# A change to a kernel

A Trainium2 kernel in raw Bass for eight cores. Each change is traced through the code before it is run; then its result is given, and at the end why.

## The kernel

This version passes the check below. Parts that the changes do not touch are left out, as marked.

~~~python
from contextlib import ExitStack
import numpy as np
import concourse.bass as bass
from concourse import mybir
F32 = mybir.dt.float32
F32R = mybir.dt.float32r
ALU = mybir.AluOpType
ACT = mybir.ActivationFunctionType
AX = mybir.AxisListType
P = 128
CORES, N, D = 8, 256, 128
T = N // P
E, F = 8, 512
FC = F // P
R = D // 2
L = 4
HEADS = 16
HD = D // HEADS
TAPS, PAD = 5, 2
J = 4
STEPS = E * FC
W1SETS = 3
SLOTS = 5
# ... lines 24 to 28 left out
LAG = 2
# ... lines 30 to 35 left out
LAST_K = 2
class Cols:
    def __init__(self, *parts):
        self.at, self.n = {}, 0
        for name, width in parts:
            self.at[name] = slice(self.n, self.n + width)
# ... lines 42 to 49 stand in the diff
TERN = Cols(("w12", 2 * F), ("h1", FC * F), ("h2", FC * F), ("w3", FC * D))
TERN_CUTS = TERN["w3"].start // TERN_CUT
TERN_READY = {n: TERN[n].stop // TERN_CUT for n in ("w12", "h1", "h2")}
LATE = Cols(("c1_w", J * TAPS), ("c2_w", J * TAPS), ("c1_b", J), ("c2_b", 1), ("f_b1", FC), ("w1_s", FC), ("w2_s", FC),
            ("h1_s", FC), ("h2_s", FC), ("gain", L + 1), ("shift", L + 1), ("bq", L), ("swap", P), ("head", HEADS),
            ("head21", HEADS), ("headmask", D), ("cos_t", T * D), ("sin_t", T * D), ("cosF", N), ("sinF", N),
            ("ln2_g", D), ("ln2_b", D), ("w3_s", D))
ATT = Cols(*[(f"{i}{w}", n) for i in range(L) for w, n in (("kv", 2 * D), ("q", D), ("qsw", D))], ("f_w1", F), ("f_w2", F))
ROWS = Cols(("kv", L * 2 * D), ("f_b2", D))
class Steps:
    def __init__(self, sem, *steps):
        self.sem, self.first, self.count, self.n = sem, {}, dict(steps), 0
        for name, count in steps:
            assert name not in self.first
            self.first[name] = self.n
            self.n += count
    def after(self, name, k=0):
        return self.first[name] + k + 1
def abreast(names):
    return [(n, t) for n in names for t in range(T)]
def in_turn(names):
    return [(n, t) for t in range(T) for n in names]
def staggered(names):
    return sorted(((n, t) for n in names for t in range(T)), key=lambda x: names.index(x[0]) + 1.5 * x[1])
def norm_steps(before=(), ends=("apply",), order=abreast):
# ... lines 75 to 79 left out
def build(nc, a, out):
    ctx = ExitStack()
    with ctx:
        def sb(name, shape, dt=F32):
            return ctx.enter_context(nc.sbuf_tensor(name, shape, dt))
        def sem(name):
            return ctx.enter_context(nc.semaphore(name))
        bank = [ctx.enter_context(nc.psum_tensor(f"bank{i}", [P, 512], F32)) for i in range(8)]
        first = sb("first", [P, FIRST.n])
        second = sb("second", [P, SECOND.n])
# ... lines 90 to 95 left out
        ident = second[:, SECOND["ident"]]
        x_t = second[:, SECOND["x_t"]].rearrange("p (t d) -> p t d", t=T)
        def col(name, k=0):
            at = LATE[name].start + k
            return late[:, at:at + 1]
        def tokens(v):
            return v.rearrange("p (t d) -> p t d", t=T)
        def tile(t):
            return slice(t * P, (t + 1) * P)
        mean_of = sb("mean_of", [P, P])
        minus_half = sb("minus_half", [P, 2 * T])
        ones = sb("ones", [P, P])
        centred = sb("centred", [P, P])
        warm = sb("warm", [P, 4])
        offset = sb("offset", [P, 1])
        st = {eps: sb(f"st{n}", [P, T, 9]) for n, eps in enumerate((1e-5, 1e-12))}
        mv = sb("mv", [P, 2, T])
        rs = sb("rs", [P, T])
        hF = sb("hF", [P, N])
        q_t = sb("q_t", [P, T, D])
        k_sb = hF[:].rearrange("p (t d) -> p t d", t=T)
        ssq = sb("ssq", [P, 2, T])
        rn = sb("rn", [P, 2, T])
        kv_t = sb("kv_t", [P, T, D])
        sum_t = sb("sum_t", [P, T, D])
        x1_t = sb("x1_t", [P, T, D])
        x1F = sb("x1F", [P, N])
        x1hi = sb("x1hi", [P, N], F32R)
        x1lo = sb("x1lo", [P, N], F32R)
# ... lines 125 to 132 left out
        both = sb("both", [P, T, E])
# ... lines 134 to 137 left out
        w1hi = sb("w1hi", [P, W1SETS, 2 * F], F32R)
        w1lo = sb("w1lo", [P, W1SETS, 2 * F], F32R)
# ... lines 140 to 142 left out
        sq = p[:, 1, 0:2].rearrange("p n (t d) -> p n t d", t=T)
# ... lines 144 to 153 left out
        def in_slots(slot, *shape):
            at, size = slot * EXPERT.n, int(np.prod(shape))
# ... lines 156 to 174 left out
        qp = kv_t[:].rearrange("p t d -> p (t d)")
# ... lines 176 to 178 left out
        hAhi, hAlo, hBhi, hBlo = (v[:, n].rearrange("p (c w) -> p c w", c=FC) for n in range(2) for v in (w1hi, w1lo))
# ... lines 180 to 185 left out
        expert_got = [sem(f"expert_got{e}") for e in range(E)]
        first_w2_got = sem("first_w2_got")
        tern_got, late_got, att_got, rows_got = sem("tern_got"), sem("late_got"), sem("att_got"), sem("rows_got")
        out_put = sem("out_put")
        w3_scaled = sem("w3_scaled")
        set_pool = Steps(sem("set_pool"), *[(name, 1) for name in ("mean_of", "half", "eps0", "eps1", "eps2", "eps3", "eps4", "eps5", "ones", "pads", "x2pad", "warm",
# ... lines 192 to 202 stand in the diff
        route_vec = Steps(sem("route_vec"), ("stats", T), ("aggr", T), ("norm", T), ("best", T), ("which", T),
                          ("less", 1), ("whichf", 1), ("first", T), ("apart", T), ("both", T), ("twice", T), ("weight", 1),
                          ("acc", 1))
        route_pool = Steps(sem("route_pool"), ("rstd", 1))
        moe_gate, moe_up, moe_gelu, moe_p = sem("moe_gate"), sem("moe_up"), sem("moe_gelu"), sem("moe_p")
        moe_y, moe_acc = sem("moe_y"), sem("moe_acc")
        diags = sem("diags")
        x2_vec = Steps(sem("x2_vec"), *norm_steps())
        x2_pool = Steps(sem("x2_pool"), ("rstd", 1), ("x2b", 1))
        tern_hi, tern_lo = sem("tern_hi"), sem("tern_lo")
        pool2 = [at for j in GELU_ORDER for at in POOL2.get(j, ())]
        conv_pe = Steps(sem("conv_pe"), ("T", T), ("tap1", len(C1_PE)), ("sum", T), *handed_pe(0))
        conv_act = Steps(sem("conv_act"), ("x2F", T), ("tap", TAPS),
                         *[x for j in GELU_ORDER for x in ((f"gelu{j}", 1), *((f"tap{at}", 1) for at in POOL2.get(j, ())))],
                         *handed_act(0))
        conv_vec = Steps(sem("conv_vec"), ("tap1", TAPS), ("q_bias", 1), ("tap2", len(VEC2)), ("both", 1), ("q_bias_sw", 1),
                         *norm_steps(before=("sum",), ends=("apply", "kv"), order=staggered))
        conv_pool = Steps(sem("conv_pool"), ("tap1", TAPS - 1), ("tap2", len(pool2) - 1), ("rstd", T))
        att_pe = [Steps(sem(f"att_pe{i}"), ("q", T), ("kmean", 1), ("kvm", 1), ("den", T), ("o0", 1), ("h_t0", 1), ("o1", 1),
                        ("h_t1", 1), *handed_pe(i + 1)) for i in range(L)]
        att_act = [Steps(sem(f"att_act{i}"), ("q0", 1), ("qsw0", 1), ("q1", 1), ("qp1", 1), ("qsw1", 1), ("hF0", 1), ("hF1", 1),
                         *handed_act(i + 1)) for i in range(L)]
        att_vec = [Steps(sem(f"att_vec{i}"), ("k0", 3), ("k1", 3), ("kmh", 1), ("q0", 2), ("qc1", 1), ("kvm", 1), ("qs1", 1),
                         ("den", 1), ("z", 1), *norm_steps(before=("oz", "sum"), order=staggered,
                                                           ends=("apply", "kv") if i + 1 < L else ("apply",))) for i in range(L)]
        att_pool = [Steps(sem(f"att_pool{i}"), ("kr0", 1), ("qp0", 1), ("rstd", T)) for i in range(L)]
        ffn_pe = Steps(sem("ffn_pe"), ("up", T * FC), ("down", T), ("T", T))
        ffn_act = Steps(sem("ffn_act"), ("gelu", T * FC))
# ... lines 231 to 233 left out
        ffn_vec = Steps(sem("ffn_vec"), *[(f"{n}{t}", 1) for n, t in ffn_order])
        ffn_pool = Steps(sem("ffn_pool"), ("irstd", T), ("orstd", T))
        ter_pe = Steps(sem("ter_pe"), ("gu", FC), ("h1", FC), ("h2", FC), ("y", T))
        behind = [(n, c) for c in range(FC + 1) for n, c in ((0, c), (1, c - 1)) if 0 <= c < FC]
        ter_act = Steps(sem("ter_act"), ("x3hi", T), *[(("silu", "hAhi")[n] + str(c), 1) for n, c in behind], ("h1", FC), ("h2", FC))
        ter_vec = Steps(sem("ter_vec"), ("x3lo", T), *[(("h", "hAlo")[n] + str(c), 1) for n, c in behind],
                        *[(f"{n}{c}", 1) for c in range(FC) for n in ("hBhi", "hBlo")], *norm_steps(order=in_turn))
        ter_pool = Steps(sem("ter_pool"), ("rstd", T))
        block = ctx.enter_context(nc.Block())
        def norm_parts(dve, steps, src, eps, ready=None, tag=""):
            def stats(t):
                if ready:
                    ready(t)
                nc.vector.bn_stats(st[eps][:, t, 0:6], src[t]).then_inc(steps.sem, 1)
            def aggr(t):
                dve.wait_ge(steps.sem, steps.after(f"{tag}stats{t}"))
                dve.wait_ge(set_pool.sem, set_pool.after("eps3"))
                nc.vector.bn_aggr(mv[:, :, t], st[eps][:, t, :]).then_inc(steps.sem, 1)
            return {tag + "stats": stats, tag + "aggr": aggr}
        def norm_apply(dve, steps, src, dst, power, t, tag=""):
            dve.wait_ge(power.sem, power.after(tag + "rstd", min(t, power.count[tag + "rstd"] - 1)))
            nc.vector.tensor_scalar(dst[:, t, :], src[t], mv[:, 0, t:t + 1], rs[:, t:t + 1], ALU.subtract, ALU.mult).then_inc(steps.sem, 1)
        def normalise(dve, steps, src, dst, eps, power, before=(), ready=None, then=None, order=abreast):
# ... lines 257 to 259 left out
            for t in range(T):
                norm_apply(dve, steps, src, dst, power, t)
                if then:
                    then(t)
        def norm_power(pool, steps, vec, tag=""):
            n = T // steps.count[tag + "rstd"]
            for t in range(0, T, n):
                pool.wait_ge(vec.sem, vec.after(f"{tag}aggr{t + n - 1}"))
                nc.gpsimd.tensor_tensor(rs[:, t:t + n], mv[:, 1, t:t + n], minus_half[:, 0:n], ALU.pow).then_inc(steps.sem, 1)
        def turn(pe, steps, src, dst, vec, name="apply", warm=None):
            for t in range(T):
                pe.wait_ge(vec.sem, vec.after(f"{name}{t}"))
                nc.tensor.transpose(dst[t][:, tile(t)], src[:, t, :], ident).then_inc(steps.sem, 1)
                if warm is not None and t < T - 1:
                    stay_warm(warm, 1)
        def hi_products(dst, whi, wlo, xhi, start):
            nc.tensor.matmul(dst, whi, xhi, start=start, stop=False)
            nc.tensor.matmul(dst, wlo, xhi, start=False, stop=False)
        def lo_product(dst, whi, xlo, stop):
            return nc.tensor.matmul(dst, whi, xlo, start=False, stop=stop)
# ... lines 280 to 286 stand in the diff
        y_bank[E - 1][T - 1] = route_bank[:, 0:D]
        turn_bank = [bank[4], bank[3]]
        sum_turned = [bank[4][:, 0:P], bank[3][:, N:N + P]]
        kv_w_bank, q_bias_bank = [bank[5]] + [bank[6]] * (L - 1), bank[2]
        conv_bank, c2_bank, vec_bank = [bank[5], bank[0]], bank[6:8], bank[1]
        kv_bank, q_bank, small_bank, kvm_bank = bank[0:2], [bank[2], bank[7]], bank[5], bank[6]
        o_bank, h_bank = q_bank, turn_bank
        kmean, den = small_bank[:, 0:1], small_bank[:, 32:32 + T * HEADS]
        up1_bank, down_bank = [bank[i] for i in (0, 1, 2, 7, 4, 3)], bank[5:7]
        tgate_bank, tup_bank = [bank[i] for i in (0, 1, 5, 3)], [bank[i] for i in (2, 7, 6, 4)]
        h1_bank, h2_bank, ty_bank = [bank[i] for i in (0, 2, 1, 7)], [bank[i] for i in (5, 6, 3, 4)], [bank[0], bank[2]]
        fw1, fw2 = att_w[:, ATT["f_w1"]], att_w[:, ATT["f_w2"]].rearrange("p (c d) -> p c d", c=FC)
        w3 = tern[:, TERN["w3"]].rearrange("p (c d) -> p c d", c=FC)
        def tern_cut(n):
            return slice(n * TERN_CUT, (n + 1) * TERN_CUT)
        def tw(v, name, k, c):
            at = TERN[name].start + k * F + c * P
            return v[:, at:at + P]
        @block.sync
        def _(sp):
            sp.dma_start(first[:], a["first"]).then_inc(first_got, 16)
            sp.dma_start(second[:], a["second"]).then_inc(second_got, 16)
# ... lines 309 to 318 left out
            sp.dma_start(att_w[:], a["att_w"]).then_inc(att_got, 16)
            sp.dma_start(tern[:], a["tern"]).then_inc(tern_got, 16)
            for t in range(T):
                sp.wait_ge(ter_vec.sem, ter_vec.after(f"apply{t}"))
                sp.dma_start(out[tile(t), :], o_t[:, t, :]).then_inc(out_put, 16)
# ... lines 324 to 347 stand in the diff
                    pe.wait_ge(moe_acc, T * (ADDED.index(FREED[e]) + 1))
                if s == FC * (E - 1):
                    pe.wait_ge(route_vec.sem, route_vec.after("acc"))
                if s == 0:
                    pe.wait_ge(first_w2_got, 16)
                pe.wait_ge(moe_p, s + 1)
                at = EXPERT["w2"].start + j * D
                apart = e == E - 1
                for t in range(T):
                    mm = nc.tensor.matmul(y_bank[e][t], p[:, e % 2, j, tile(t)], expert[:, e % SLOTS, at:at + D],
                                          start=(j == 0 and (t == 0 or apart)), stop=(j == FC - 1 and (t == T - 1 or apart)))
                    if j == FC - 1:
                        mm.then_inc(moe_y, 1)
            def route_h():
                pe.wait_ge(router_got, 16)
                pe.wait_ge(set_pool.sem, set_pool.after("ones"))
                pe.wait_ge(mix_act.sem, mix_act.after("x1F", T - 1))
                for t in range(T):
                    nc.tensor.matmul(route_bank[:, t * R:(t + 1) * R], ones[0:1, :], router[0:1, ROUTER["br1"]],
                                     start=(t == 0), stop=False)
                for t in range(T):
                    mm = nc.tensor.matmul(route_bank[:, t * R:(t + 1) * R], x1F[:, tile(t)], router[:, ROUTER["wr1"]],
                                          start=False, stop=(t == T - 1))
                mm.then_inc(route_pe.sem, 1)
            def route_turn():
                for t in range(T):
                    pe.wait_ge(route_vec.sem, route_vec.after("norm", t))
                    mm = nc.tensor.transpose(route_bank[0:R, N + t * P:N + (t + 1) * P], hn[:, t, :], ident)
                mm.then_inc(route_pe.sem, 1)
            def route_logits():
# ... lines 378 to 381 left out
                for t in range(T):
                    mm = nc.tensor.matmul(route_bank[:, t * E:(t + 1) * E], hT[:, tile(t)], router[0:R, ROUTER["wr2"]],
                                          start=False, stop=(t == T - 1))
                mm.then_inc(route_pe.sem, 1)
            def route_weights():
                pe.wait_ge(route_vec.sem, route_vec.after("weight"))
                for t in range(T):
                    mm = nc.tensor.transpose(route_bank[0:E, N + t * P:N + (t + 1) * P], wts[:, t, :], ident)
                mm.then_inc(route_pe.sem, 1)
            def route_bias():
                pe.wait_ge(route_act.sem, route_act.after("wT"))
                for t in range(T):
                    mm = nc.tensor.matmul(route_bank[:, tile(t)], wT[:, tile(t)], router[0:E, ROUTER["e_b2"]], start=True, stop=True)
# ... lines 395 to 427 stand in the diff
                down(s)
            def kv_weights(i):
                pe.wait_ge(set_pool.sem, set_pool.after("centred"))
                pe.wait_ge(kv_scaled, 2 * i + 1)
                nc.tensor.matmul(kv_w_bank[i][:, 0:2 * D], centred[:], gain_w[:, i, :], start=True, stop=True)
# ... lines 433 to 435 left out
            def early_kv(i, m, act, vec, between=None):
                for t in range(T):
                    pe.wait_ge(vec.sem, vec.after(f"sum{t}"))
                    nc.tensor.transpose(sum_turned[t], sum_t[:, t, :], ident).then_inc(m.sem, 1)
# ... lines 440 to 461 left out
            pe.wait_ge(set_pool.sem, set_pool.after("x2pad"))
            for n in range(len(C1_PE)):
                for k in range(TAPS):
                    mm = nc.tensor.matmul(conv_bank[n][:, 0:N], diag1[:, n * TAPS + k, :], x2F[:, k:k + N],
                                          start=(k == 0), stop=(k == TAPS - 1))
                mm.then_inc(conv_pe.sem, 1)
# ... lines 468 to 477 left out
            pe.wait_ge(conv_vec.sem, conv_vec.after("both"))
# ... lines 479 to 484 left out
            for i in range(L):
# ... lines 486 to 488 left out
                for t in range(T):
                    pe.wait_ge(was_act.sem, was_act.after(f"nF{t}"))
                    for n in range(2):
                        mm = nc.tensor.matmul(q_bank[t][:, tile(n)], q_w[:, i, tile(n)], nF[:, tile(t)], start=True, stop=True)
                    mm.then_inc(m.sem, 1)
                    pe.wait_ge(was_act.sem, was_act.after(f"k{t}"))
                    mm = nc.tensor.matmul(kmean, kg[:, t, :], mean_of[:, 0:1], start=(t == 0), stop=(t == T - 1))
# ... lines 496 to 537 left out
            for t in range(T):
                nc.tensor.matmul(down_bank[t][:, 0:D], hF[:, tile(t)], ident, start=False, stop=False)
                for c in range(FC):
                    pe.wait_ge(ffn_act.sem, ffn_act.after("gelu", t * FC + c))
                    mm = nc.tensor.matmul(down_bank[t][:, 0:D], ffh[:, c, tile(t)], fw2[:, c, :], start=False, stop=(c == FC - 1))
                mm.then_inc(ffn_pe.sem, 1)
# ... lines 544 to 548 left out
            for c in range(FC):
                gate, up = tgate_bank[c][:, 0:N], tup_bank[c][:, 0:N]
# ... lines 551 to 554 left out
                lo_product(up, tw(thi, "w12", 1, c), x3lo[:], True).then_inc(ter_pe.sem, 1)
            for name, dst, hi, lo, got, n in (("h1", h1_bank, hAhi, hAlo, (ter_act, "hAhi"), "hAlo"),
                                              ("h2", h2_bank, hBhi, hBlo, (ter_vec, "hBhi"), "hBlo")):
                pe.wait_ge(tern_lo, TERN_READY[name])
                for k in range(FC - LAST_K):
# ... lines 560 to 565 left out
                    for c in range(FC):
                        lo_product(dst[c][:, 0:N], tw(thi, name, k, c), lo[:, k, :], False)
                for c in range(FC):
                    for k in range(FC - LAST_K, FC):
                        if c == 0:
                            pe.wait_ge(ter_vec.sem, ter_vec.after(f"{n}{k}"))
                        hi_products(dst[c][:, 0:N], tw(thi, name, k, c), tw(tlo, name, k, c), hi[:, k, :], False)
                        mm = lo_product(dst[c][:, 0:N], tw(thi, name, k, c), lo[:, k, :], k == FC - 1)
                    mm.then_inc(ter_pe.sem, 1)
                if name == "h1":
                    for t in range(T):
                        pe.wait_ge(ter_act.sem, ter_act.after("h1", t))
                        nc.tensor.matmul(ty_bank[t][:, 0:D], ident, x3_t[:, t, :], start=True, stop=False)
            pe.wait_ge(w3_scaled, 1)
            for t in range(T):
                for k in range(FC):
                    pe.wait_ge(ter_act.sem, ter_act.after("h2", k))
                    mm = nc.tensor.matmul(ty_bank[t][:, 0:D], h2[:, k, tile(t)], w3[:, k, :], start=False, stop=(k == FC - 1))
                mm.then_inc(ter_pe.sem, 1)
        @block.scalar
# ... lines 586 to 599 stand in the diff
                    act.wait_ge((moe_gate, moe_up)[part], FC * (e - W1SETS + 1))
                half = slice(F, 2 * F) if part == 0 else slice(0, F)
                nc.scalar.copy(w1hi[:, e % W1SETS, half], expert[:, e % SLOTS, EXPERT["w1"]][:, half]).then_inc(w1_hi, 1)
            split_w1(0, 0)
            split_w1(0, 1)
            for t in range(T):
                act.wait_ge(mix_pe.sem, mix_pe.after("T", t))
                nc.scalar.copy(x1hi[:, tile(t)], x1_bank[t][:, tile(t)]).then_inc(mix_act.sem, 1)
            for t in range(T):
                act.wait_ge(mix_vec.sem, mix_vec.after("x1lo", t))
                nc.scalar.copy(x1F[:, tile(t)], x1_bank[t][:, tile(t)]).then_inc(mix_act.sem, 1)
# ... lines 611 to 619 left out
            def route_wT():
                act.wait_ge(route_pe.sem, route_pe.after("wT"))
                nc.scalar.copy(wT[:], route_bank[0:E, N:2 * N]).then_inc(route_act.sem, 1)
            def split_tern(n):
                act.wait_ge(tern_got, 16)
                nc.scalar.copy(thi[:, tern_cut(n)], tern[:, tern_cut(n)]).then_inc(tern_hi, 1)
            def scaled_kv(i):
# ... lines 627 to 629 left out
                for dst, by in ((gain_w, "gain"), (shift_w, "shift")):
                    nc.scalar.mul(dst[:, i, :], att_w[:, ATT[f"{i}kv"]], col(by, i)).then_inc(kv_scaled, 1)
            def scaled_q(i):
                at = slice(ATT[f"{i}q"].start, ATT[f"{i}qsw"].stop)
                nc.scalar.mul(q_w[:, i, :], att_w[:, at], col("gain", i)).then_inc(q_scaled, 1)
            aside = {9: route_gelu, 15: route_lead, 20: route_wT, **{25 + i: lambda i=i: scaled_kv(i) for i in range(L)},
                     29: lambda: scaled_q(0)}
            for s in range(STEPS):
# ... lines 638 to 640 left out
                act.wait_ge(moe_gate, s + 1)
                if s >= 2:
                    act.wait_ge(moe_p, s - 1)
                at = ROUTER["e_b1"].start + e * 2 * FC + FC + j
                nc.scalar.activation(g[:, s % 2, :], gate_bank[s % 2][:, 0:N], ACT.Gelu_apprx_tanh,
                                     bias=router[:, at:at + 1]).then_inc(moe_gelu, 1)
# ... lines 647 to 650 left out
            act.wait_ge(set_pool.sem, set_pool.after("warm"))
# ... lines 652 to 676 left out
                act.wait_ge(conv_pe.sem, conv_pe.after("T", t))
# ... lines 678 to 684 left out
            for j in GELU_ORDER:
# ... lines 686 to 691 left out
                src = c1F[:, j, inner] if j == C1_POOL else (conv_bank[C1_PE.index(j)] if j in C1_PE else vec_bank)[:, 0:N]
                nc.scalar.activation(c1F[:, j, inner], src, ACT.Gelu, bias=col("c1_b", j)).then_inc(conv_act.sem, 1)
                for at in POOL2.get(j, ()):
                    act.wait_ge(conv_act.sem, conv_act.after(f"gelu{at[0]}"))
                    nc.scalar.mul(tap2[pool2.index(at)], c1F[:, at[0], at[1]:at[1] + N],
                                  col("c2_w", at[0] * TAPS + at[1])).then_inc(conv_act.sem, 1)
# ... lines 698 to 701 left out
            act.wait_ge(set_pool.sem, set_pool.after("offset"))
# ... lines 703 to 719 left out
            for n in range(T * FC):
                t, c = divmod(n, FC)
                act.wait_ge(ffn_pe.sem, ffn_pe.after("up", n))
# ... lines 723 to 725 left out
            for t in range(T):
                act.wait_ge(ffn_pe.sem, ffn_pe.after("T", t))
                nc.scalar.copy(x3hi[:, tile(t)], turn_bank[t][:, tile(t)]).then_inc(ter_act.sem, 1)
            for n, c in behind:
# ... lines 730 to 734 left out
                else:
                    act.wait_ge(ter_vec.sem, ter_vec.after(f"h{c}"))
                    nc.scalar.copy(hAhi[:, c, :], ffh[:, c, :]).then_inc(ter_act.sem, 1)
            nc.scalar.activation(warm[:, 3:4], warm[:, 0:1], ACT.Gelu)
            for name, scale, src in (("h1", "h1_s", h1_bank), ("h2", "h2_s", h2_bank)):
                for c in range(FC):
                    act.wait_ge(ter_pe.sem, ter_pe.after(name, c))
                    if name == "h2":
                        act.wait_ge(ter_vec.sem, ter_vec.after(f"hBlo{c}"))
                    nc.scalar.activation(h2[:, c, :], src[c][:, 0:N], ACT.Gelu, scale=col(scale, c)).then_inc(ter_act.sem, 1)
# ... lines 745 to 767 stand in the diff
            def summed(t):
                dve.wait_ge(m.sem, m.after(f"sum{t}"))
            def split_first(part):
                dve.wait_ge(w1_hi, part + 1)
                half = slice(F, 2 * F) if part == 0 else slice(0, F)
                nc.vector.tensor_tensor(w1lo[:, 0, half], expert[:, 0, EXPERT["w1"]][:, half], w1hi[:, 0, half].bitcast(F32),
# ... lines 774 to 787 stand in the diff
            logits = [route_bank[:, t * E:(t + 1) * E] for t in range(T)]
            first_of = [route_bank[:, (T + t) * E:(T + t + 1) * E] for t in range(T)]
            def after(name, k=0):
                dve.wait_ge(route_vec.sem, route_vec.after(name, k))
            def route_hidden():
                dve.wait_ge(route_pe.sem, route_pe.after("h"))
                for t in range(T):
                    nc.vector.bn_stats(rst[:, t, 0:6], hidden[t]).then_inc(route_vec.sem, 1)
                dve.wait_ge(set_pool.sem, set_pool.after("eps5"))
# ... lines 797 to 799 left out
            def route_norm():
                dve.wait_ge(route_pool.sem, route_pool.after("rstd"))
                for t in range(T):
                    nc.vector.tensor_scalar(hn[:, t, :], hidden[t], rmv[:, 0, t:t + 1], rrs[:, t:t + 1],
                                            ALU.subtract, ALU.mult).then_inc(route_vec.sem, 1)
# ... lines 805 to 825 left out
            def route_weights():
                dve.wait_ge(route_act.sem, route_act.after("lead"))
                for t in range(T):
                    after("both", t)
                    nc.vector.scalar_tensor_tensor(out=twice[:, t, :], in0=apart[:, t, :], scalar=lead[:, t:t + 1], in1=both[:, t, :],
                                                   op0=ALU.mult, op1=ALU.add).then_inc(route_vec.sem, 1)
                after("twice", T - 1)
                nc.vector.tensor_scalar(wts[:], twice[:], 0.5, None, ALU.mult).then_inc(route_vec.sem, 1)
# ... lines 834 to 848 left out
            def add(e):
                for t in range(T):
                    add_tile(e, t)
            def kv_bias(i):
                dve.wait_ge(rows_got, 16)
                dve.wait_ge(kv_scaled, 2 * i + 2)
                at = ROWS["kv"].start + i * 2 * D
# ... lines 856 to 867 left out
            aside = {2: [route_hidden], 5: [route_norm], 12: [route_best], 13: [route_which], 14: [route_first], 15: [route_second], 17: [route_weights],
# ... lines 869 to 872 left out
            for s in range(STEPS):
# ... lines 874 to 878 left out
                at = ROUTER["e_b1"].start + e * 2 * FC + j
# ... lines 880 to 905 left out
            at = LATE["bq"].start
# ... lines 907 to 923 left out
            def kv_scaled_by(i, m, pe):
                def kv(t):
                    dve.wait_ge(pe.sem, pe.after("kv", t))
# ... lines 927 to 937 left out
            for i in range(L):
# ... lines 939 to 947 left out
                def turned_q(t, part):
                    dst, src, at, by = ((qc, qg, "q", "cosF"), (qs, qsg, "qsw", "sinF"))[part]
# ... lines 950 to 988 left out
                dve.wait_ge(ffn_pe.sem, ffn_pe.after("down", t))
# ... lines 990 to 993 left out
            def with_shift(t):
# ... lines 995 to 998 left out
                nc.vector.scalar_tensor_tensor(out=sums[t], in0=xhat[:, t, :], scalar=rs[:, t:t + 1], in1=x2b_t[:, t, :],
                                               op0=ALU.mult, op1=ALU.add).then_inc(m.sem, 1)
# ... lines 1001 to 1014 left out
            for n, c in behind:
                if n == 0:
                    dve.wait_ge(ter_act.sem, ter_act.after(f"silu{c}"))
                    nc.vector.scalar_tensor_tensor(out=ffh[:, c, :], in0=tup_bank[c][:, 0:N], scalar=col("w2_s", c), in1=u[:, c % 2, :],
                                                   op0=ALU.mult, op1=ALU.mult).then_inc(m.sem, 1)
# ... lines 1020 to 1024 left out
            nc.vector.tensor_tensor(w3, w3, late[:, LATE["w3_s"]].unsqueeze(1).to_broadcast([P, FC, D]), ALU.mult).then_inc(w3_scaled, 1)
# ... lines 1026 to 1032 left out
            normalise(dve, m, [ty_bank[t][:, 0:D] for t in range(T)], o_t, 1e-5, ter_pool, (), last_sum, order=in_turn)
        @block.gpsimd
        def _(pool):
            nc.gpsimd.memset(mean_of[:], 1.0 / N).then_inc(set_pool.sem, 1)
            nc.gpsimd.memset(minus_half[:], -0.5).then_inc(set_pool.sem, 1)
            for stats, m2 in ((st[1e-5], 1e-5 * D), (st[1e-12], 1e-12 * D), (rstat[0], 1e-6 * R)):
                nc.gpsimd.memset(stats[:, :, 6:8], 0.0).then_inc(set_pool.sem, 1)
                nc.gpsimd.memset(stats[:, :, 8:9], m2).then_inc(set_pool.sem, 1)
            nc.gpsimd.memset(ones[:], 1.0).then_inc(set_pool.sem, 1)
            nc.gpsimd.memset(c1F[:], 0.0).then_inc(set_pool.sem, 1)
            nc.gpsimd.memset(x2F[:], 0.0).then_inc(set_pool.sem, 1)
            nc.gpsimd.memset(warm[:], 0.0).then_inc(set_pool.sem, 1)
# ... lines 1045 to 1052 stand in the diff
                nc.gpsimd.tensor_tensor(w1lo[:, e % W1SETS, half], expert[:, e % SLOTS, EXPERT["w1"]][:, half],
                                        w1hi[:, e % W1SETS, half].bitcast(F32), ALU.subtract).then_inc(w1_lo, 1)
            norm_power(pool, mix_pool, mix_vec)
            pool.wait_ge(mix_vec.sem, mix_vec.after(f"apply{T - 1}"))
            for e in range(1, E):
                if e == 2:
                    pool.wait_ge(route_vec.sem, route_vec.after("aggr", T - 1))
                    nc.gpsimd.tensor_tensor(rstat[2][:], rstat[1][:, 1, :], minus_half[:, 0:T], ALU.pow).then_inc(route_pool.sem, 1)
                if e == 6:
                    pool.wait_ge(second_got, 16)
                    nc.gpsimd.tensor_scalar(centred[:], ident, 1.0 / D, None, ALU.subtract).then_inc(set_pool.sem, 1)
# ... lines 1064 to 1067 left out
            for k in range(1, TAPS):
# ... lines 1069 to 1071 left out
                nc.gpsimd.tensor_tensor(c1, tap[:, 0, :] if k == 1 else c1, tap[:, k, :], ALU.add).then_inc(conv_pool.sem, 1)
            for n in range(1, len(pool2)):
# ... lines 1074 to 1076 left out
                nc.gpsimd.tensor_tensor(c2P[:], tap2[0] if n == 1 else c2P[:], tap2[n], ALU.add).then_inc(conv_pool.sem, 1)
            norm_power(pool, conv_pool, conv_vec)
            nc.gpsimd.tensor_tensor(x2b_t[:], x2_t[:], late[:, LATE["ln2_b"]].unsqueeze(1).to_broadcast([P, T, D]),
                                    ALU.add).then_inc(x2_pool.sem, 1)
            for i in range(L):
                act, m = att_act[i], att_pool[i]
                pool.wait_ge(att_vec[i].sem, att_vec[i].after("k0", 2))
                nc.gpsimd.tensor_tensor(kr0[:], kc[:, 0, :], ks[:, 0, :], ALU.add).then_inc(m.sem, 1)
                pool.wait_ge(act.sem, act.after("q0"))
                nc.gpsimd.tensor_scalar(qp[:, tile(0)], qg[:, tile(0)], 0.21, None, ALU.add).then_inc(m.sem, 1)
# ... lines 1087 to 1104 left out
def by_tile(x):
    return x.reshape(-1, P, x.shape[-1]).transpose(1, 0, 2).reshape(P, -1)
def packed(cols, parts):
    m = np.concatenate([np.asarray(parts[n], np.float32).reshape(P, -1) for n in cols.at], axis=1)
    assert m.shape == (P, cols.n)
    return np.ascontiguousarray(m)
def kernel(**inputs):
# ... lines 1112 to 1122 left out
    shared = {
# ... lines 1124 to 1130 left out
        "tern": packed(TERN, {
            "w12": np.concatenate([v["L1_ffn_w1_w"].T, v["L1_ffn_w2_w"].T], axis=1), "h1": by_tile(v["L1_ffn_h1_w"].T),
            "h2": by_tile(v["L1_ffn_h2_w"].T), "w3": by_tile(v["L1_ffn_w3_w"].T)}),
        "late": packed(LATE, {
# ... lines 1135 to 1138 left out
            "gain": np.concatenate([v["L1_attn_ln0_g"][None], v["L1_attn_lnA_g"]]).T,
            "shift": np.concatenate([v["L1_attn_ln0_b"][None], v["L1_attn_lnA_b"]]).T,
            "bq": v["L1_attn_bq"].T, "swap": c["ident"][swapped],
            "ln2_g": row(v["L1_attn_ln2_g"]), "ln2_b": row(v["L1_attn_ln2_b"]), "w3_s": row(v["L1_ffn_w3_s"]), **c}),
        "att_w": packed(ATT, {
            **{f"{i}kv": np.concatenate([v["L1_attn_Wk"][i], v["L1_attn_Wv"][i]], axis=1) for i in range(L)},
            **{f"{i}q": v["L1_attn_Wq"][i] for i in range(L)}, **{f"{i}qsw": v["L1_attn_Wq"][i][:, swapped] for i in range(L)},
            "f_w1": v["L1_attn_W1"], "f_w2": by_tile(v["L1_attn_W2"])}),
    }
    rows = np.concatenate([np.concatenate([v["L1_attn_bk"], v["L1_attn_bv"]], axis=1).reshape(1, -1), v["L1_attn_b2"].reshape(1, -1)],
                          axis=1)
# ... lines 1150 to 1157 stand in the diff
    build(nc, aps, out)
    r = _run(nc, [{f"in_{n}": x for n, x in m.items()} for m in maps], core_ids=list(range(CORES)))
    return np.stack([r.results[b]["out"] for b in range(CORES)])
~~~

## The check

Each version is built for the chip and then run in the instruction-level simulator with its race detector on. The run must end, and the outputs must be finite and agree with the reference within bounds. A version can fail by a data race, a semaphore race, a deadlock, NaN or inf, wrong values, a read of memory that it has not written, or a refusal by the build. The simulator fills memory that was never written with NaN and refuses most reads of bytes that still belong to an earlier tile.

## Change 1, to the kernel above

~~~diff
--- before.py
+++ after.py
@@ -42,8 +42,8 @@
             self.n += width
     def __getitem__(self, name):
         return self.at[name]
-FIRST = Cols(("xF", N), ("wkv", 2 * D))
-SECOND = Cols(("wq", D), ("x_t", T * D), ("ident", P))
+FIRST = Cols(("xF", N), ("wk", D))
+SECOND = Cols(("wvq", 2 * D), ("x_t", T * D), ("ident", P))
 ROUTER = Cols(("wr1", R), ("br1", R), ("r_g", 1), ("r_b", 1), ("wr2", E), ("br2", E), ("number", E),
               ("e_b1", 2 * FC * E), ("e_b2", D))
 EXPERT = Cols(("w1", 2 * F), ("w2", FC * D))
@@ -192,11 +192,11 @@
                                                                    "offset", "centred")])
         q_scaled, q_biased = sem("q_scaled"), sem("q_biased")
         kv_scaled, kv_biased, kv_made, kv_kept = sem("kv_scaled"), sem("kv_biased"), sem("kv_made"), sem("kv_kept")
-        mix_pe = Steps(sem("mix_pe"), ("k", T), ("q", T), ("v", T), ("mean", 1), ("T", T))
-        mix_act = Steps(sem("mix_act"), ("k2", T), ("k", T), ("q2", T), ("x1hi", T), ("x1F", T))
-        mix_vec = Steps(sem("mix_vec"), ("clipk", 1), ("clipq", 1), ("kv", T), ("q", T),
+        mix_pe = Steps(sem("mix_pe"), ("k", T), ("vq", T), ("mean", 1), ("T", T))
+        mix_act = Steps(sem("mix_act"), ("k2", T), ("k", T), *[(f"{n}{t}", 1) for n, t in in_turn(("q2", "q"))], ("x1hi", T), ("x1F", T))
+        mix_vec = Steps(sem("mix_vec"), ("clipk0", 1), ("clipk1", 1), ("kv0", 1), ("kv_rk0", 1), ("kv1", 1), ("clipq0", 1), ("kv_sum", 1), ("clipq1", 1),
                         *norm_steps(before=("gated", "sum")), ("x1lo", T))
-        mix_pool = Steps(sem("mix_pool"), ("rk", 1), ("rq", 1), ("rstd", 1))
+        mix_pool = Steps(sem("mix_pool"), ("rk", T), ("rq", T), ("rstd", 1))
         w1_hi, w1_lo, first_lo = sem("w1_hi"), sem("w1_lo"), sem("first_lo")
         route_pe = Steps(sem("route_pe"), ("h", 1), ("hT", 1), ("logit", 1), ("wT", 1), ("b2", 1))
         route_act = Steps(sem("route_act"), ("gelu", 1), ("lead", 1), ("wT", 1))
@@ -280,7 +280,7 @@
         def stay_warm(dst, n):
             for _ in range(n):
                 nc.tensor.matmul(dst[:, 0:P], mean_of[:], mean_of[:], start=True, stop=True)
-        k0_bank, v0_bank, q0_bank, mean_bank, x1_bank = bank[0:2], bank[2:4], bank[4:6], bank[6], [bank[3], bank[2]]
+        k0_bank, vq0_bank, mean_bank, x1_bank = bank[0:2], bank[4:6], bank[6], [bank[3], bank[2]]
         gate_bank, up_bank, route_bank = bank[4:6], bank[6:8], bank[2]
         y_bank = [[(bank[0], bank[1], bank[3])[e % YB][:, (e // YB % 2) * N + t * D:(e // YB % 2) * N + (t + 1) * D] for t in range(T)]
                   for e in range(E)]
@@ -324,24 +324,20 @@
             sp.wait_ge(out_put, 16 * T)
         @block.tensor
         def _(pe):
-            xF, wkv, wq = first[:, FIRST["xF"]], first[:, FIRST["wkv"]], second[:, SECOND["wq"]]
+            xF, wk, wvq = first[:, FIRST["xF"]], first[:, FIRST["wk"]], second[:, SECOND["wvq"]]
             pe.wait_ge(set_pool.sem, set_pool.after("mean_of"))
             stay_warm(up_bank[1], 6)
             pe.wait_ge(first_got, 16)
             for t in range(T):
-                nc.tensor.matmul(k0_bank[t][:, 0:D], xF[:, tile(t)], wkv[:, 0:D], start=True, stop=True).then_inc(mix_pe.sem, 1)
+                nc.tensor.matmul(k0_bank[t][:, 0:D], xF[:, tile(t)], wk, start=True, stop=True).then_inc(mix_pe.sem, 1)
             pe.wait_ge(second_got, 16)
             for t in range(T):
-                nc.tensor.matmul(q0_bank[t][:, 0:D], xF[:, tile(t)], wq, start=True, stop=True).then_inc(mix_pe.sem, 1)
-            for t in range(T):
-                nc.tensor.matmul(v0_bank[t][:, 0:D], xF[:, tile(t)], wkv[:, D:2 * D], start=True, stop=True).then_inc(mix_pe.sem, 1)
+                nc.tensor.matmul(vq0_bank[t][:, 0:2 * D], xF[:, tile(t)], wvq, start=True, stop=True).then_inc(mix_pe.sem, 1)
             stay_warm(up_bank[1], 1)
-            for t in range(T):
-                pe.wait_ge(mix_vec.sem, mix_vec.after("kv", t))
-                mm = nc.tensor.matmul(mean_bank[:, 0:D], mean_of[:], kv_t[:, t, :], start=(t == 0), stop=(t == T - 1))
-            mm.then_inc(mix_pe.sem, 1)
+            pe.wait_ge(mix_vec.sem, mix_vec.after("kv_sum"))
+            nc.tensor.matmul(mean_bank[:, 0:D], mean_of[:], kv_t[:, 1, :], start=True, stop=True).then_inc(mix_pe.sem, 1)
             stay_warm(up_bank[1], 12)
-            turn(pe, mix_pe, x1_t, x1_bank, mix_vec, warm=up_bank[1])
+            turn(pe, mix_pe, x1_t, x1_bank, mix_vec)
             def down(s):
                 e, j = divmod(s, FC)
                 if j == 0 and e in FREED:
@@ -395,33 +391,48 @@
                 mm.then_inc(route_pe.sem, 1)
             def w1_ready(e, part):
                 pe.wait_ge(w1_hi, 2 * e + part + 1)
-                if e == 0:
-                    pe.wait_ge(first_lo, part + 1)
-                else:
-                    pe.wait_ge(w1_lo, 2 * (e - 1) + part + 1)
-            aside = {1: route_h, 8: route_turn, 11: route_logits, 19: route_weights, 21: route_bias}
+                pe.wait_ge(w1_lo, 2 * (e - 1) + part + 1)
+            def gate_at(s):
+                return slice(F + s % FC * P, F + (s % FC + 1) * P)
+            def up_at(s):
+                return slice(s % FC * P, (s % FC + 1) * P)
+            def first_two():
+                hi, lo = w1hi[:, 0], w1lo[:, 0]
+                gates = [(gate_bank[s][:, 0:N], gate_at(s)) for s in range(2)]
+                ups = [(up_bank[s][:, 0:N], up_at(s)) for s in range(2)]
+                pe.wait_ge(w1_hi, 2)
+                for dst, at in gates + ups:
+                    nc.tensor.matmul(dst, hi[:, at], x1hi[:], start=True, stop=False)
+                pe.wait_ge(first_lo, 1)
+                for dst, at in gates:
+                    nc.tensor.matmul(dst, lo[:, at], x1hi[:], start=False, stop=False)
+                pe.wait_ge(mix_vec.sem, mix_vec.after("x1lo", T - 1))
+                for dst, at in gates:
+                    lo_product(dst, hi[:, at], x1lo[:], True).then_inc(moe_gate, 1)
+                for dst, at in ups:
+                    lo_product(dst, hi[:, at], x1lo[:], False)
+                pe.wait_ge(first_lo, 2)
+                for dst, at in ups:
+                    nc.tensor.matmul(dst, lo[:, at], x1hi[:], start=False, stop=True).then_inc(moe_up, 1)
+            aside = {8: route_turn, 11: route_logits, 19: route_weights, 21: route_bias}
             pe.wait_ge(mix_act.sem, mix_act.after("x1hi", T - 1))
-            for s in range(STEPS):
+            first_two()
+            route_h()
+            for s in range(2, STEPS):
                 e, j = divmod(s, FC)
                 hi, lo = w1hi[:, e % W1SETS], w1lo[:, e % W1SETS]
                 if j == 0:
                     w1_ready(e, 0)
-                if s >= 2:
-                    pe.wait_ge(moe_gelu, s - 1)
-                gate_w, up_w = (slice(F + j * P, F + (j + 1) * P), slice(j * P, (j + 1) * P))
+                pe.wait_ge(moe_gelu, s - 1)
                 gate, up = gate_bank[s % 2][:, 0:N], up_bank[s % 2][:, 0:N]
-                hi_products(gate, hi[:, gate_w], lo[:, gate_w], x1hi[:], True)
-                if s == 0:
-                    pe.wait_ge(mix_vec.sem, mix_vec.after("x1lo", T - 1))
-                lo_product(gate, hi[:, gate_w], x1lo[:], True).then_inc(moe_gate, 1)
-                if s >= 2:
-                    pe.wait_ge(moe_p, s - 1)
+                hi_products(gate, hi[:, gate_at(s)], lo[:, gate_at(s)], x1hi[:], True)
+                lo_product(gate, hi[:, gate_at(s)], x1lo[:], True).then_inc(moe_gate, 1)
+                pe.wait_ge(moe_p, s - 1)
                 if j == 0:
                     w1_ready(e, 1)
-                hi_products(up, hi[:, up_w], lo[:, up_w], x1hi[:], True)
-                lo_product(up, hi[:, up_w], x1lo[:], True).then_inc(moe_up, 1)
-                if s >= LAG:
-                    down(s - LAG)
+                hi_products(up, hi[:, up_at(s)], lo[:, up_at(s)], x1hi[:], True)
+                lo_product(up, hi[:, up_at(s)], x1lo[:], True).then_inc(moe_up, 1)
+                down(s - LAG)
                 if s in aside:
                     aside[s]()
             for s in range(STEPS - LAG, STEPS):
@@ -586,14 +597,17 @@
         def _(act):
             act.wait_ge(set_pool.sem, set_pool.after("warm"))
             nc.scalar.activation(warm[:, 1:2], warm[:, 0:1], ACT.Gelu_apprx_tanh)
-            for n, (name, src) in enumerate((("k", k0_bank), ("q", q0_bank))):
-                for t in range(T):
-                    act.wait_ge(mix_pe.sem, mix_pe.after(name, t))
-                    nc.scalar.activation(sq[:, n, t, :], src[t][:, 0:D], ACT.Square,
-                                         accum_out=ssq[:, n, t:t + 1]).then_inc(mix_act.sem, 1)
-                if name == "k":
-                    for t in range(T):
-                        nc.scalar.copy(k_sb[:, t, :], k0_bank[t][:, 0:D]).then_inc(mix_act.sem, 1)
+            for t in range(T):
+                act.wait_ge(mix_pe.sem, mix_pe.after("k", t))
+                nc.scalar.activation(sq[:, 0, t, :], k0_bank[t][:, 0:D], ACT.Square,
+                                     accum_out=ssq[:, 0, t:t + 1]).then_inc(mix_act.sem, 1)
+            for t in range(T):
+                nc.scalar.copy(k_sb[:, t, :], k0_bank[t][:, 0:D]).then_inc(mix_act.sem, 1)
+            for t in range(T):
+                act.wait_ge(mix_vec.sem, mix_vec.after(f"kv{t}"))
+                nc.scalar.activation(sq[:, 1, t, :], vq0_bank[t][:, D:2 * D], ACT.Square,
+                                     accum_out=ssq[:, 1, t:t + 1]).then_inc(mix_act.sem, 1)
+                nc.scalar.copy(q_t[:, t, :], vq0_bank[t][:, D:2 * D]).then_inc(mix_act.sem, 1)
             def split_w1(e, part):
                 act.wait_ge(expert_got[e], 16)
                 if e >= W1SETS:
@@ -745,23 +759,33 @@
         @block.vector
         def _(dve):
             m = mix_vec
-            for n, name in enumerate(("k2", "q2")):
-                dve.wait_ge(mix_act.sem, mix_act.after(name, T - 1))
-                nc.vector.tensor_scalar(ssq[:, n, :], ssq[:, n, :], 1e-24, None, ALU.max).then_inc(m.sem, 1)
-            dve.wait_ge(mix_pool.sem, mix_pool.after("rk"))
-            for t in range(T):
+            def clipped(n, t, ready):
+                dve.wait_ge(mix_act.sem, ready)
+                nc.vector.tensor_scalar(ssq[:, n, t:t + 1], ssq[:, n, t:t + 1], 1e-24, None, ALU.max).then_inc(m.sem, 1)
+            def k_by_v(t):
                 dve.wait_ge(mix_act.sem, mix_act.after("k", t))
-                dve.wait_ge(mix_pe.sem, mix_pe.after("v", t))
-                nc.vector.scalar_tensor_tensor(out=kv_t[:, t, :], in0=v0_bank[t][:, 0:D], scalar=rn[:, 0, t:t + 1], in1=k_sb[:, t, :],
-                                               op0=ALU.mult, op1=ALU.mult).then_inc(m.sem, 1)
-            dve.wait_ge(mix_pool.sem, mix_pool.after("rq"))
-            for t in range(T):
-                nc.vector.tensor_scalar(q_t[:, t, :], q0_bank[t][:, 0:D], rn[:, 1, t:t + 1], None, ALU.mult).then_inc(m.sem, 1)
+                dve.wait_ge(mix_pe.sem, mix_pe.after("vq", t))
+                nc.vector.tensor_tensor(kv_t[:, t, :], vq0_bank[t][:, 0:D], k_sb[:, t, :], ALU.mult).then_inc(m.sem, 1)
+            clipped(0, 0, mix_act.after("k2", 0))
+            clipped(0, 1, mix_act.after("k2", 1))
+            k_by_v(0)
+            dve.wait_ge(m.sem, m.after("kv0"))
+            dve.wait_ge(mix_pool.sem, mix_pool.after("rk", 0))
+            nc.vector.tensor_scalar(kv_t[:, 0, :], kv_t[:, 0, :], rn[:, 0, 0:1], None, ALU.mult).then_inc(m.sem, 1)
+            k_by_v(1)
+            clipped(1, 0, mix_act.after("q20"))
+            dve.wait_ge(m.sem, m.after("kv1"))
+            dve.wait_ge(mix_pool.sem, mix_pool.after("rk", 1))
+            nc.vector.scalar_tensor_tensor(out=kv_t[:, 1, :], in0=kv_t[:, 1, :], scalar=rn[:, 0, 1:2], in1=kv_t[:, 0, :],
+                                           op0=ALU.mult, op1=ALU.add).then_inc(m.sem, 1)
+            clipped(1, 1, mix_act.after("q21"))
             dve.wait_ge(mix_pe.sem, mix_pe.after("mean"))
             sums = [sum_t[:, t, :] for t in range(T)]
             def gated(t):
-                dve.wait_ge(m.sem, m.after("q", t))
-                nc.vector.tensor_tensor(sums[t], q_t[:, t, :], mean_bank[:, 0:D], ALU.mult).then_inc(m.sem, 1)
+                dve.wait_ge(mix_act.sem, mix_act.after(f"q{t}"))
+                dve.wait_ge(mix_pool.sem, mix_pool.after("rq", t))
+                nc.vector.scalar_tensor_tensor(out=sums[t], in0=q_t[:, t, :], scalar=rn[:, 1, t:t + 1], in1=mean_bank[:, 0:D],
+                                               op0=ALU.mult, op1=ALU.mult).then_inc(m.sem, 1)
             def with_x(t):
                 dve.wait_ge(m.sem, m.after(f"gated{t}"))
                 nc.vector.tensor_tensor(sums[t], sums[t], x_t[:, t, :], ALU.add).then_inc(m.sem, 1)
@@ -774,14 +798,14 @@
                                         ALU.subtract).then_inc(first_lo, 1)
             for part, t in abreast((gated, with_x, *norm_parts(dve, m, sums, 1e-5, summed).values())):
                 part(t)
+            for t in range(T):
+                norm_apply(dve, m, sums, x1_t, mix_pool, t)
             split_first(0)
-            for t in range(T):
-                norm_apply(dve, m, sums, x1_t, mix_pool, t)
-            split_first(1)
             for t in range(T):
                 dve.wait_ge(mix_act.sem, mix_act.after("x1hi", t))
                 nc.vector.tensor_tensor(x1lo[:, tile(t)], x1_bank[t][:, tile(t)], x1hi[:, tile(t)].bitcast(F32),
                                         ALU.subtract).then_inc(m.sem, 1)
+            split_first(1)
             number = router[:, ROUTER["number"]]
             rst, rmv, rrs = rstat
             hidden = [route_bank[:, t * R:(t + 1) * R] for t in range(T)]
@@ -1045,8 +1069,9 @@
             nc.gpsimd.memset(offset[:], 0.21).then_inc(set_pool.sem, 1)
             pool.wait_ge(set_pool.sem, set_pool.after("half"))
             for n, name in enumerate(("clipk", "clipq")):
-                pool.wait_ge(mix_vec.sem, mix_vec.after(name))
-                nc.gpsimd.tensor_tensor(rn[:, n, :], ssq[:, n, :], minus_half[:, 0:T], ALU.pow).then_inc(mix_pool.sem, 1)
+                for t in range(T):
+                    pool.wait_ge(mix_vec.sem, mix_vec.after(f"{name}{t}"))
+                    nc.gpsimd.tensor_tensor(rn[:, n, t:t + 1], ssq[:, n, t:t + 1], minus_half[:, 0:1], ALU.pow).then_inc(mix_pool.sem, 1)
             def split_w1(e, part):
                 pool.wait_ge(w1_hi, 2 * e + part + 1)
                 half = slice(F, 2 * F) if part == 0 else slice(0, F)
@@ -1150,8 +1175,8 @@
     shared["rows"] = np.ascontiguousarray(rows)
     wq, wk, wv = (v["L0_attn_W_" + n].T for n in "qkv")
     x = v["L0_attn_x"]
-    maps = [{"first": packed(FIRST, {"xF": x[b].T, "wkv": np.concatenate([wk, wv], axis=1)}),
-             "second": packed(SECOND, {"wq": wq, "x_t": by_tile(x[b]), "ident": c["ident"]}), **shared} for b in range(CORES)]
+    maps = [{"first": packed(FIRST, {"xF": x[b].T, "wk": wk}),
+             "second": packed(SECOND, {"wvq": np.concatenate([wv, wq], axis=1), "x_t": by_tile(x[b]), "ident": c["ident"]}), **shared} for b in range(CORES)]
     nc = _bacc.Bacc("TRN2", target_bir_lowering=False, num_devices=CORES)
     aps = {n: nc.dram_tensor(f"in_{n}", m.shape, F32, kind="ExternalInput").ap() for n, m in maps[0].items()}
     out = nc.dram_tensor("out", (N, D), F32, kind="ExternalOutput").ap()
~~~

### Trace

1. The diff, hunk by hunk.
 - `FIRST`, `SECOND` and the input maps: `first` becomes xF (256) and wk (128), 384 columns. `second` becomes wvq (256), x_t (256) and ident (128), 640 columns.
 - The `Steps` of `mix_pe`, `mix_act`, `mix_vec` and `mix_pool` are renamed and recounted.
 - `vq0_bank = bank[4:6]` replaces the v banks 2, 3 and the q banks 4, 5.
 - PE prologue: one 256-column vq product per tile, one mean matmul on `kv_t[:, 1]`, no warm matmul in `turn`.
 - PE expert loop: `first_two()` and `route_h()` are peeled off, and the loop starts at s=2.
 - ACT: squares of k, copies of k, then per tile the square of q and a copy of q into `q_t`.
 - DVE: per-column clips, `k_by_v`, an in-place scale, an in-place sum, `gated` with the rn scalar. `split_first` moves around the applies and x1lo.
 - Pool: rn is made one column at a time.

2. Layout. `np.concatenate([wv, wq], axis=1)` puts v in columns 0:128 and q in 128:256. `vq0_bank[t][:, 0:2 * D]` is 256 fp32, 1 KiB of a 2 KiB bank. DVE reads `0:D` as v, ACT reads `D:2 * D` as q. These match. Total input columns are unchanged at 1024.

3. `mix_act` counts. `in_turn(("q2", "q"))` gives q20, q0, q21, q1. Declared values: k2 1, 2; k 3, 4; q20 5, q0 6, q21 7, q1 8; x1hi 9, 10; x1F 11, 12. ACT issues two squares, two copies, then square and copy for t=0 and for t=1, then x1hi and x1F. Every number fits.

4. `mix_vec` counts. Declared: clipk0 1, clipk1 2, kv0 3, kv_rk0 4, kv1 5, clipq0 6, kv_sum 7, clipq1 8. Issue: clipped(0,0), clipped(0,1), k_by_v(0), the scale by rn, k_by_v(1), clipped(1,0), the sum, clipped(1,1). They are equal. Next come gated 9, 10, sum 11, 12, stats 13, 14, aggr 15, 16, apply 17, 18 and x1lo 19, 20, assuming the left-out body of `norm_steps` lists them as `abreast` does; `split_first` increments `first_lo` only, so moving it shifts no number.

5. `mix_pe` is k 1, 2; vq 3, 4; mean 5; T 6, 7. Issue agrees. `mix_pool` is rk 1, 2; rq 3, 4; rstd 5. Pool issues n=0 for t=0, 1, then n=1, then `norm_power`, whose n is T // 1 = 2 and which waits for aggr1. Good.

6. Can the prologue lock up? kv0 needs k copy 0 and vq 0. ACT's q20 needs kv0 only. kv_rk0 needs rk0, which needs clipk0. kv1 needs k copy 1 and vq 1. clipq0 needs q20, already enabled. kv_sum needs rk1, from clipk1. clipq1 needs q21, which needs kv1. Pool's rq0 sits behind rk1, enabled by value 2. No edge points backwards, hence no cycle.

7. Is there a bank conflict in banks 4 and 5, shared by DVE and ACT? The PSUM page of the Trainium skill counts two readers on one bank as a collision, even at disjoint columns. For bank 4, DVE reads in `k_by_v(0)`, and ACT holds on `mix_vec.after(f"kv{t}")`, i.e. 3. DVE never reads bank 4 afterwards, because `gated` takes q from `q_t` in SBUF. For bank 5 the value is 5. PE's vq t=1 goes to bank 5 while DVE is in bank 4. The wait closes this question.

8. In-place reads on DVE. The scale waits for kv0 before reading `kv_t[:, 0, :]`. The sum reads `kv_t[:, 1, :]` and `kv_t[:, 0, :]`; waiting for 5 covers kv_rk0 at 4 as well, since the queue is strict FIFO. rn columns come after `mix_pool` waits 1 and 2. PE reads `kv_t[:, 1, :]` after 7. The result is kv0·rk0 + kv1·rk1 times 1/N, the old mean in another rounding order.

9. ssq and rn are split by column. ACT's accumulator for column t is complete at k2 t or q2t, which `clipped` waits for. Pool reads column 0 while DVE writes column 1; the bytes are disjoint. `minus_half[:, 0:1]` is covered by the wait on "half".

10. `gated(t)`: in0 is SBUF, in1 is `mean_bank` in PSUM, and rn is a pointer scalar: one PSUM tensor input, legal on VectorE. It waits for mean, q{t} and rq t. Does `with_x` still see `second`? PE waited `second_got` before mean, and DVE waits for mean.

11. Removed v and q waits. `sq` aliases `p[:, 1, 0:2]`, which DVE writes later at e=1. `gated(1)` waits for q1 = 8, behind the last square at 7, so that overwrite is ordered. `k_sb` in hF has finished being read when kv1 arrives.

12. `x1_bank` is banks 3 and 2, formerly v banks and now idle before the transposes. x1hi 0 lets DVE read bank 3 while ACT may be in bank 2. DVE reads bank 2 after x1hi 1. ACT's x1F t waits for x1lo t. No pair overlaps.

13. `first_two`, banks 4 to 7. Before it PE waits for x1hi 1 = 10, so the q copies, `k_by_v` and both `gated` reads of bank 6 are past. `w1_hi` ≥ 2 covers both halves of expert 0. Each of the four banks holds one group: first matmul `start=True`, the others False. Gates receive hi·xhi, lo·xhi, hi·xlo. Ups receive hi·xhi, hi·xlo, lo·xhi, with stop on the last. Interleaving is harmless because each `first_mm` clears only its own bank.

14. Is `first_lo` the right half? DVE's part 0 writes `slice(F, 2 * F)`, the gate columns; `gate_at(0)` is 512:640. The gates wait for 1. The ups read 0:128 and 128:256 of lo after `first_lo` 2. The new DVE order is applies, split_first(0), x1lo, split_first(1). PE needs 1, then x1lo, then 2, in the same order. ACT made both hi halves before x1hi, so `split_first(0)` cannot stall x1lo in a cycle.

15. `moe_gate` and `moe_up` each reach 2 in `first_two` and then rise by one per s to 32. At s=2 PE waits for `moe_gelu` 1 and `moe_p` 1, as formerly. At s=3 it waits for 2 and 2. At s=4, j=0, `w1_ready(1, 0)` waits for w1_hi 3 and w1_lo 1. At s=31 it waits for 30. ACT's refill of set 0 at e=3 waits for 4, after s=3. `down(0)` still occurs at s=2.

16. `route_h` writes bank 2 after x1F 1 = 12, which follows x1lo 1 = 20; ACT and DVE have left bank 2. It precedes `down(0)`, as the old aside at s=1 did. x1F waits on nothing from the expert loop.

17. Left-out lines 309 to 318 and 611 to 619 could name old steps; no printed line does, so nothing rests on them.

18. Weighing. No fault has been found. The riskiest new access is ACT's read of q in a bank whose v half DVE reads, closed by `act.wait_ge(mix_vec.sem, mix_vec.after(f"kv{t}"))`. The next is the peeled accumulation, closed by the `first_lo` waits and separate banks. The forecast is that the version passes.

Verdict before the run: it passes the check (chance of passing: 90 in 100).

### Result

The version passed the check. It also gave the right result on a Trainium2 chip.

## Why change 1 passed

A near version failed with a data race:

~~~text
PsumBankConflict: PSUM bank conflict (core 0): Activation READ(bank0) and the earlier DVE READ(bank0) both use PSUM bank 0, partitions 0-31, and nothing orders them: the earlier instruction is DVE instruction #1 and engine Activation is only synchronized with DVE instructions through #0.
Prior Instruction I-1410 : DVE TensorCopy wait:S[mix_pe]>=1 out=[dt.float32@hF_set:[[256, 128], [1, 128]]] in=[dt.float32@bank0_set:[[512, 128], [1, 128]]]  update:S[mix_vec]++1
[cut]
~~~

From that version to this one (the hunks that bear on the fault; 4 others are left out):

~~~diff
--- before.py
+++ after.py
@@ -194,9 +193,9 @@
         q_scaled, q_biased = sem("q_scaled"), sem("q_biased")
         kv_scaled, kv_biased, kv_made, kv_kept = sem("kv_scaled"), sem("kv_biased"), sem("kv_made"), sem("kv_kept")
-        mix_pe = Steps(sem("mix_pe"), ("kv", T), ("q", T), ("mean", 1), ("T", T))
-        mix_act = Steps(sem("mix_act"), ("k2", T), ("q2", T), ("q", T), ("x1hi", T), ("x1F", T))
-        mix_vec = Steps(sem("mix_vec"), *[(f"{n}{t}", 1) for t in range(T) for n in ("k", "kv", "clipk")], ("by_rk", T), ("clipq", 1),
+        mix_pe = Steps(sem("mix_pe"), ("k", T), ("vq", T), ("mean", 1), ("T", T))
+        mix_act = Steps(sem("mix_act"), ("k2", T), ("k", T), *[(f"{n}{t}", 1) for n, t in in_turn(("q2", "q"))], ("x1hi", T), ("x1F", T))
+        mix_vec = Steps(sem("mix_vec"), ("clipk0", 1), ("clipk1", 1), ("kv0", 1), ("kv_rk0", 1), ("kv1", 1), ("clipq0", 1), ("kv_sum", 1), ("clipq1", 1),
                         *norm_steps(before=("gated", "sum")), ("x1lo", T))
-        mix_pool = Steps(sem("mix_pool"), ("rk", T), ("rq", 1), ("rstd", 1))
+        mix_pool = Steps(sem("mix_pool"), ("rk", T), ("rq", T), ("rstd", 1))
         w1_hi, w1_lo, first_lo = sem("w1_hi"), sem("w1_lo"), sem("first_lo")
         route_pe = Steps(sem("route_pe"), ("h", 1), ("hT", 1), ("logit", 1), ("wT", 1), ("b2", 1))
@@ -282,5 +281,5 @@
             for _ in range(n):
                 nc.tensor.matmul(dst[:, 0:P], mean_of[:], mean_of[:], start=True, stop=True)
-        kv0_bank, q0_bank, mean_bank, x1_bank = bank[0:2], bank[4:6], bank[6], [bank[3], bank[2]]
+        k0_bank, vq0_bank, mean_bank, x1_bank = bank[0:2], bank[4:6], bank[6], [bank[3], bank[2]]
         gate_bank, up_bank, route_bank = bank[4:6], bank[6:8], bank[2]
         y_bank = [[(bank[0], bank[1], bank[3])[e % YB][:, (e // YB % 2) * N + t * D:(e // YB % 2) * N + (t + 1) * D] for t in range(T)]
@@ -326,17 +325,16 @@
         @block.tensor
         def _(pe):
-            xF, wkv, wq = first[:, FIRST["xF"]], first[:, FIRST["wkv"]], second[:, SECOND["wq"]]
+            xF, wk, wvq = first[:, FIRST["xF"]], first[:, FIRST["wk"]], second[:, SECOND["wvq"]]
             pe.wait_ge(set_pool.sem, set_pool.after("mean_of"))
-            stay_warm(up_bank[1], 7)
+            stay_warm(up_bank[1], 6)
             pe.wait_ge(first_got, 16)
             for t in range(T):
-                nc.tensor.matmul(kv0_bank[t][:, 0:2 * D], xF[:, tile(t)], wkv, start=True, stop=True).then_inc(mix_pe.sem, 1)
+                nc.tensor.matmul(k0_bank[t][:, 0:D], xF[:, tile(t)], wk, start=True, stop=True).then_inc(mix_pe.sem, 1)
             pe.wait_ge(second_got, 16)
             for t in range(T):
-                nc.tensor.matmul(q0_bank[t][:, 0:D], xF[:, tile(t)], wq, start=True, stop=True).then_inc(mix_pe.sem, 1)
-            for t in range(T):
-                pe.wait_ge(mix_vec.sem, mix_vec.after("by_rk", t))
-                mm = nc.tensor.matmul(mean_bank[:, 0:D], by_rk[:, t, :], kv_t[:, t, :], start=(t == 0), stop=(t == T - 1))
-            mm.then_inc(mix_pe.sem, 1)
+                nc.tensor.matmul(vq0_bank[t][:, 0:2 * D], xF[:, tile(t)], wvq, start=True, stop=True).then_inc(mix_pe.sem, 1)
+            stay_warm(up_bank[1], 1)
+            pe.wait_ge(mix_vec.sem, mix_vec.after("kv_sum"))
+            nc.tensor.matmul(mean_bank[:, 0:D], mean_of[:], kv_t[:, 1, :], start=True, stop=True).then_inc(mix_pe.sem, 1)
             stay_warm(up_bank[1], 12)
             turn(pe, mix_pe, x1_t, x1_bank, mix_vec)
@@ -600,11 +598,15 @@
             act.wait_ge(set_pool.sem, set_pool.after("warm"))
             nc.scalar.activation(warm[:, 1:2], warm[:, 0:1], ACT.Gelu_apprx_tanh)
-            for n, (name, src) in enumerate((("kv", kv0_bank), ("q", q0_bank))):
-                for t in range(T):
-                    act.wait_ge(mix_pe.sem, mix_pe.after(name, t))
-                    nc.scalar.activation(sq[:, n, t, :], src[t][:, 0:D], ACT.Square,
-                                         accum_out=ssq[:, n, t:t + 1]).then_inc(mix_act.sem, 1)
-            for t in range(T):
-                nc.scalar.copy(q_t[:, t, :], q0_bank[t][:, 0:D]).then_inc(mix_act.sem, 1)
+            for t in range(T):
+                act.wait_ge(mix_pe.sem, mix_pe.after("k", t))
+                nc.scalar.activation(sq[:, 0, t, :], k0_bank[t][:, 0:D], ACT.Square,
+                                     accum_out=ssq[:, 0, t:t + 1]).then_inc(mix_act.sem, 1)
+            for t in range(T):
+                nc.scalar.copy(k_sb[:, t, :], k0_bank[t][:, 0:D]).then_inc(mix_act.sem, 1)
+            for t in range(T):
+                act.wait_ge(mix_vec.sem, mix_vec.after(f"kv{t}"))
+                nc.scalar.activation(sq[:, 1, t, :], vq0_bank[t][:, D:2 * D], ACT.Square,
+                                     accum_out=ssq[:, 1, t:t + 1]).then_inc(mix_act.sem, 1)
+                nc.scalar.copy(q_t[:, t, :], vq0_bank[t][:, D:2 * D]).then_inc(mix_act.sem, 1)
             def split_w1(e, part):
                 act.wait_ge(expert_got[e], 16)
@@ -758,22 +760,29 @@
         def _(dve):
             m = mix_vec
-            for t in range(T):
-                dve.wait_ge(mix_pe.sem, mix_pe.after("kv", t))
-                nc.vector.tensor_copy(k_sb[:, t, :], kv0_bank[t][:, 0:D]).then_inc(m.sem, 1)
-                dve.wait_ge(m.sem, m.after(f"k{t}"))
-                nc.vector.tensor_tensor(kv_t[:, t, :], kv0_bank[t][:, D:2 * D], k_sb[:, t, :], ALU.mult).then_inc(m.sem, 1)
-                dve.wait_ge(mix_act.sem, mix_act.after("k2", t))
-                nc.vector.tensor_scalar(ssq[:, 0, t:t + 1], ssq[:, 0, t:t + 1], 1e-24, None, ALU.max).then_inc(m.sem, 1)
-            dve.wait_ge(set_pool.sem, set_pool.after("mean_of"))
-            for t in range(T):
-                dve.wait_ge(mix_pool.sem, mix_pool.after("rk", t))
-                nc.vector.tensor_scalar(by_rk[:, t, :], mean_of[:], rn[:, 0, t:t + 1], None, ALU.mult).then_inc(m.sem, 1)
-            dve.wait_ge(mix_act.sem, mix_act.after("q2", T - 1))
-            nc.vector.tensor_scalar(ssq[:, 1, :], ssq[:, 1, :], 1e-24, None, ALU.max).then_inc(m.sem, 1)
-            dve.wait_ge(mix_pool.sem, mix_pool.after("rq"))
+            def clipped(n, t, ready):
+                dve.wait_ge(mix_act.sem, ready)
+                nc.vector.tensor_scalar(ssq[:, n, t:t + 1], ssq[:, n, t:t + 1], 1e-24, None, ALU.max).then_inc(m.sem, 1)
+            def k_by_v(t):
+                dve.wait_ge(mix_act.sem, mix_act.after("k", t))
+                dve.wait_ge(mix_pe.sem, mix_pe.after("vq", t))
+                nc.vector.tensor_tensor(kv_t[:, t, :], vq0_bank[t][:, 0:D], k_sb[:, t, :], ALU.mult).then_inc(m.sem, 1)
+            clipped(0, 0, mix_act.after("k2", 0))
+            clipped(0, 1, mix_act.after("k2", 1))
+            k_by_v(0)
+            dve.wait_ge(m.sem, m.after("kv0"))
+            dve.wait_ge(mix_pool.sem, mix_pool.after("rk", 0))
+            nc.vector.tensor_scalar(kv_t[:, 0, :], kv_t[:, 0, :], rn[:, 0, 0:1], None, ALU.mult).then_inc(m.sem, 1)
+            k_by_v(1)
+            clipped(1, 0, mix_act.after("q20"))
+            dve.wait_ge(m.sem, m.after("kv1"))
+            dve.wait_ge(mix_pool.sem, mix_pool.after("rk", 1))
+            nc.vector.scalar_tensor_tensor(out=kv_t[:, 1, :], in0=kv_t[:, 1, :], scalar=rn[:, 0, 1:2], in1=kv_t[:, 0, :],
+                                           op0=ALU.mult, op1=ALU.add).then_inc(m.sem, 1)
+            clipped(1, 1, mix_act.after("q21"))
             dve.wait_ge(mix_pe.sem, mix_pe.after("mean"))
             sums = [sum_t[:, t, :] for t in range(T)]
             def gated(t):
-                dve.wait_ge(mix_act.sem, mix_act.after("q", t))
+                dve.wait_ge(mix_act.sem, mix_act.after(f"q{t}"))
+                dve.wait_ge(mix_pool.sem, mix_pool.after("rq", t))
                 nc.vector.scalar_tensor_tensor(out=sums[t], in0=q_t[:, t, :], scalar=rn[:, 1, t:t + 1], in1=mean_bank[:, 0:D],
                                                op0=ALU.mult, op1=ALU.mult).then_inc(m.sem, 1)
~~~

The easiest break is two engines reading one PSUM bank. Banks 4 and 5 now hold v, read by DVE in `k_by_v(t)`, beside q, read by ACT. Both products come from one matmul, so `mix_pe` alone would release both readers. `act.wait_ge(mix_vec.sem, mix_vec.after(f"kv{t}"))` makes ACT wait for 3, then 5, and DVE then takes q from `q_t` in SBUF.

The near version shows the fault. DVE's `tensor_copy(k_sb[:, t, :], kv0_bank[t][:, 0:D])` waited for `mix_pe` ≥ 1. ACT's `Square` of `kv0_bank[t]`, the only ACT read of those banks in the printed prologue, waited for the same count. The message has ACT synchronized with DVE only through #0, while the copy is #1.

In this version ACT alone reads `k0_bank`: the square and then `nc.scalar.copy(k_sb[:, t, :], k0_bank[t][:, 0:D])`, and DVE waits for `mix_act.after("k", t)` before using `k_sb` from SBUF.

The deciding rule is on the PSUM page and in the message: two different engines in one bank and quadrant conflict, even read against read. The kernel before the change had v in its own banks and q read by DVE only after the squares, through `clipq` and `rq`.

The trace in hindsight. The forecast was right. Step 7 decided it: it found the two-reader banks and closed them with the `kv{t}` wait, at 3 and 5. One sentence of step 7 is too wide: "DVE never reads bank 4 afterwards" holds for the prologue only, since DVE reads bank 4 much later as `tup_bank[3]`; the conclusion about v and q does not depend on it. The recounts hold: `mix_act` 12, `mix_vec` 20, `mix_pe` 7, `mix_pool` 5, and `moe_gate` and `moe_up` 32 each.

One gap: no step traces banks 0 and 1, the k banks, though the near version failed in bank 0; they are safe because only ACT reads them in the prologue. Step 4 rested on the left-out body of `norm_steps`, and step 11 on an unprinted DVE write to `p`. Step 17 left lines 309 to 318 and 611 to 619 open. The pass settles these doubts for the checker, and the right result on the chip agrees.

To carry over. When a change packs two products into one PSUM bank or moves a PSUM read to another engine, list every reader of each bank and find the wait that orders each pair of engines. A shared wait on the matmul's semaphore does not order two readers.
